# A change to a kernel

A Trainium2 kernel in raw Bass. Each change is traced through the code before it is run; then its result is given, and at the end why.

## The inputs

From the reference program:

~~~python
kernel_name = 'mk_xattn_ffn_d2_seqx_r4_af35d9'
~~~

The reference program's inputs, by name, type and shape:

~~~text
x: float32 [1, 2048, 256]
ctx_1024: float32 [1, 1601, 256]
mask_Bx1x1xS2_ff1: float32 [1, 1, 1, 1601]
mask_BxS2_bf0: bool [1, 1601]
L0_xattn_wq: float32 [256, 256]
L0_xattn_bq: float32 [256]
L0_xattn_wk: float32 [256, 256]
L0_xattn_bk: float32 [256]
L0_xattn_wv: float32 [256, 256]
L0_xattn_bv: float32 [256]
L0_xattn_wo: float32 [256, 256]
L0_xattn_bo: float32 [256]
L0_ffn_g_shared: float32 [256]
L0_ffn_W1_s: float32 [2, 256, 1024]
L0_ffn_b1_s: float32 [2, 1024]
L0_ffn_W2_s: float32 [2, 1024, 256]
L0_ffn_b2_s: float32 [2, 256]
L0_ffn_g_routed: float32 [256]
L0_ffn_W1_r: float32 [8, 256, 1024]
L0_ffn_b1_r: float32 [8, 1024]
L0_ffn_W2_r: float32 [8, 1024, 256]
L0_ffn_b2_r: float32 [8, 256]
L0_ffn_centroids: float32 [256, 8]
L1_xattn_Wq: float32 [256, 256]
L1_xattn_bq: float32 [256]
L1_xattn_Wk: float32 [256, 256]
L1_xattn_bk: float32 [256]
L1_xattn_Wv: float32 [256, 256]
L1_xattn_bv: float32 [256]
L1_xattn_Wo: float32 [256, 256]
L1_xattn_bo: float32 [256]
L1_ffn_theta: float32 [256, 256]
L1_ffn_phi: float32 [256, 256]
L1_ffn_theta_noise: float32 [256, 256]
L1_ffn_phi_noise: float32 [256, 256]
~~~

## The kernel

This version passes the check below. Parts that the changes do not touch are left out, as marked.

~~~python
import concourse.bass as bass
from concourse import mybir
from contextlib import ExitStack
F32 = mybir.dt.float32
BF16 = mybir.dt.bfloat16
F16 = mybir.dt.float16
U8 = mybir.dt.uint8
ALU = mybir.AluOpType
ACT = mybir.ActivationFunctionType
AX = mybir.AxisListType
P = 128
S = 2048
KV = 1601
D = 256
DH = D // P
H = 16
HD = D // H
NT = S // P
KT = (KV + P - 1) // P
KLAST = KV - (KT - 1) * P
CH = 512
NC = S // CH
TPC = CH // P
GROUP = 32
QH = P // GROUP
NQ = H // QH
UNITS = NC * NQ
PARTS = 2
PRODUCTS = ((0, 0), (0, 1), (1, 0))
HALF = P // 2
BLOCK_HEADS = P // HD
E_S, E_R = 2, 8
# ... lines 33 to 35 left out
KCH = [(n, min(CH, KV - n)) for n in range(0, KV, CH)]
BCH = [(n, CH) for n in range(0, KV - CH, CH)] + [(KV - 66, 66)]
# ... lines 38 to 40 left out
MASK_ROW = SHIFT_ROW + PARTS
STACK = MASK_ROW + PARTS
WSCALE = 64.0
# ... lines 44 to 48 left out
PIECE = DH * HID // 2
HPIECE = PIECE // 2
# ... lines 51 to 62 left out
FIRST_CUT = [sum(CUTS_OF[:u]) for u in range(UNITS + 1)]
# ... lines 64 to 69 left out
FILLS = 14
WARM = 24
# ... lines 72 to 87 stand in the diff
def m_of(t):
    return KLAST if t == KT - 1 else P
def side_pieces(layer):
    order = []
    for c in range(NC + 1):
        done, ahead = c >= 1, c + 1 < NC
        turns = [("turn", c + 1, 0), ("turn", c + 1, 1)] if ahead else []
# ... lines 95 to 105 stand in the diff
    for b in range(2):
        for j in range(QH):
            eng.dma_start(wo[GROUP * j + HD * b:GROUP * j + HD * (b + 1), :, :],
                          w.wo.rearrange("(i b j r) n -> b j r i n", i=DH, b=2, j=QH)[b, j]).then_inc(wo_loaded, 16)
    with nc.allow_non_contiguous_dma("a bias per row of values"):
        for b in range(2):
            for j in range(QH):
                eng.dma_start(bvp[GROUP * j + HD * b:GROUP * j + HD * (b + 1), :],
                              w.bv.rearrange("(i b j r) -> b j r i", i=DH, b=2, j=QH)[b, j]).then_inc(bv_loaded, 16)
def attention(nc, g, layer):
    w = g.attn[layer]
    first = layer == 0
    at = side_pieces(layer)
    with ExitStack() as es:
        sb = lambda name, shape, dt: es.enter_context(nc.sbuf_tensor(f"{name}_{layer}", shape, dt))
        sem = lambda name: nc.alloc_semaphore(name=f"{name}_{layer}")
        kraw = sb("kst", [P, H // 2, KV + 1], F32)
        kst = kraw[:].bitcast(F16)
        v = sb("v", [P, KT, NQ, QH, GROUP], F32)
        prob = sb("prob", [P, P_RING, QH, CH], F32)
# ... lines 126 to 154 left out
        flags = sb("flags", [1, 4], F32)
        warm = sb("warm", [1, 2], F32)
# ... lines 157 to 162 stand in the diff
            logit = sb("logit", [P, TPC, 2 * E_R], F32)
            more = sb("more", [P, 2 * CH], F32)
        qst = g.zone[:].bitcast(F16).rearrange("p (b i s) -> p b i s", b=Q_RING, i=2)[:, :, :, 0:CH]
        flat_prob = prob[:].rearrange("p b j s -> p (b j s)")
        ctx = flat_prob[:, 0:KT * D].rearrange("p (t d) -> p t d", d=D)
        wk = flat_prob[:, KT * D:KT * D + 2 * D].rearrange("p (c n) -> p c n", c=DH)
        wv = flat_prob[:, KT * D + 2 * D:KT * D + 4 * D].rearrange("p (c n) -> p c n", c=DH)
# ... lines 170 to 172 left out
        if not first:
            wk, wv, wq = (g.pre[:, n:n + 2 * D].rearrange("p (c n) -> p c n", c=DH) for n in (0, 2 * D, 9 * D))
# ... lines 175 to 185 left out
        osum = late[:, 2 * CH:3 * CH]
# ... lines 187 to 189 left out
        if first:
            piece = [late[:, 6 * CH:7 * CH], late[:, 7 * CH:8 * CH], more[:, 0:CH]]
# ... lines 192 to 196 left out
        else:
            power = late[:, 6 * CH:14 * CH].rearrange("p (t d) -> p t d", d=D)
            back0 = qraw[:].rearrange("p o r (n d) -> p (o r n) d", d=D)
            home = [back0] + [kraw[:, :, KV // 2 + 2 + c * D:KV // 2 + 2 + (c + 1) * D] for c in range(NC - 1)]
            back = g.ctxT[:].rearrange("p h k -> p (h k)")[:, 0:GATHERS * D].rearrange("p (n d) -> p n d", d=D)
        banks = g.banks
        score = [banks[:, 2 * i:2 * i + 2, :] for i in range(S_RING)]
# ... lines 204 to 209 stand in the diff
        tailbank = [score[0][:, 0, :], score[0][:, 1, :], score[1][:, 0, :], score[1][:, 1, :]]
        x_loaded = [sem(f"x_loaded{c}") for c in range(NC)]
# ... lines 212 to 214 left out
        prepared, sel_ready, v_cleared, mask_step, maskt_ready, heads_ready = (
            sem(n) for n in ("prepared", "sel_ready", "v_cleared", "mask_step", "maskt_ready", "heads_ready"))
        mask_stored, shift_stored, b_loaded, q_stored = (sem(n) for n in ("mask_stored", "shift_stored", "b_loaded", "q_stored"))
        shifts_loaded, m_shifted = sem("shifts_loaded"), sem("m_shifted")
        k_loaded = [sem(f"k_loaded{q}") for q in range(NQ)]
        q_loaded = [sem(f"q_loaded{b}") for b in range(Q_RING)]
        turned, untangled, projected, high_ready, k_split = (
            sem(n) for n in ("turned", "untangled", "projected", "high_ready", "k_split"))
        brow_ready, a_done, a_ready, product_ready, normed, sized = (
            sem(n) for n in ("brow_ready", "a_done", "a_ready", "product_ready", "normed", "sized"))
        widest_ready, flag_step, v_projected, v_ready = (
            sem(n) for n in ("widest_ready", "flag_step", "v_projected", "v_ready"))
# ... lines 227 to 232 stand in the diff
        side_done, side_free = sem("side_done"), sem("side_free")
        bo_added, ostat_step, ovar_ready, pool_step, orstd_ready, oscale_step = (
# ... lines 235 to 248 left out
        else:
# ... lines 250 to 253 left out
            tail_step, tail_high, squared = (sem(n) for n in ("tail_step", "tail_high", "squared"))
# ... lines 255 to 260 left out
        bounds = [("y", o, n) for o in range(DH) for n in range(len(BCH))]
# ... lines 262 to 267 left out
        NCT = DH * len(KCH) if first else 0
# ... lines 269 to 271 left out
        def lanes_of(a, s):
            return slice(HALF * a + s, HALF * a + SHIFT_ROW, len(K_STACK))
        def stack_rows(dram, part, quad, k0, k1):
            o, half = quad // 2, quad % 2
            rows = dram[part, o * P:(o + 1) * P, k0:k1]
            return rows.rearrange("(r t i a) k -> t a r i k", r=HD, t=2, a=2)[half]
# ... lines 278 to 284 stand in the diff
        def packed(c, i):
            return scratch[:] if i == 0 and c % 2 else hpk[:, i, :]
        def loads_of(u):
            b, n = u % Q_RING, u // Q_RING
            return Q_FIRST[b] + Q_LOADS * n if b < NQ else Q_LOADS * (n + 1)
        def sides_before(u):
            return sum(unit_of(*name) < u for name in at)
# ... lines 292 to 296 left out
        def beside(b):
            return v[:].rearrange("p t (i b) j n -> p t b i j n", b=2)[:, :, b, :, :, HD * (1 - b):HD * (2 - b)]
# ... lines 299 to 321 left out
        def _(sp):
# ... lines 323 to 330 left out
            def load_queries(u):
# ... lines 332 to 334 left out
                for s, part in enumerate(Q_STACK):
                    rows = stack_rows(g.q_dram, part, quad, c * CH, (c + 1) * CH)
                    for a in range(2):
                        sp.dma_start(qst[lanes_of(a, s), b, :, :], rows[a]).then_inc(q_loaded[b], 16)
            def load_shifts(u):
                b, c, quad = u % Q_RING, u // NQ, u % NQ
                rows = g.shift_dram[:, quad * QH:(quad + 1) * QH, c * CH:(c + 1) * CH].rearrange("p (i a) k -> a p i k", a=2)
                for a in range(2):
                    sp.dma_start(qst[HALF * a + SHIFT_ROW:HALF * a + STACK, b, :, :], rows[a]).then_inc(q_loaded[b], 16)
            def load_cut(k):
                e, q, half = piece_of(k)
                if q < DH:
                    src = g.w1_of(e)[q * P:(q + 1) * P, half * HPIECE:(half + 1) * HPIECE]
# ... lines 348 to 540 left out
        def _(pool):
            def clear_values():
# ... lines 543 to 553 stand in the diff
                nc.gpsimd.affine_select(out=g.ident[:], in_=g.ident[:], compare_op=ALU.not_equal, fill=1.0,
                                        base=0, pattern=[[-1, P]], channel_multiplier=1).then_inc(prepared, 1)
# ... lines 556 to 558 left out
                nc.gpsimd.affine_select(out=g.lane[:], in_=g.lane[:], compare_op=ALU.is_ge, fill=0.0, base=0,
                                        pattern=[[-GROUP, QH]], channel_multiplier=1).then_inc(sel_ready, 1)
                pool.wait_ge(sel_ready, 3)
                nc.gpsimd.affine_select(out=g.lane[:], in_=g.lane[:], compare_op=ALU.is_ge, fill=0.0, base=HD - 1,
                                        pattern=[[GROUP, QH]], channel_multiplier=-1).then_inc(sel_ready, 1)
# ... lines 564 to 678 left out
        def _(act):
# ... lines 680 to 687 left out
            def untangle_context(n):
                act.wait_ge(turned, n + 1)
                n0, wd = KCH[n // DH]
                nc.scalar.activation(g.ctxT[:, n % DH, n0:n0 + wd], turn[n % 2][:, 0:wd], ACT.Copy).then_inc(untangled, 1)
            def high_weights():
                loaded(wq_loaded, 32)
                nc.scalar.activation(wqp[:, 0], wq, ACT.Copy, scale=QSCALE).then_inc(wq_high, 1)
            def untangle_queries():
                for h in range(DH):
                    act.wait_ge(turned, NCT + h + 1)
                    nc.scalar.activation(xpT[:, 0, h, :], turn[h], ACT.Copy).then_inc(turn_high, 1)
            def high_part(kind, o, n):
                if job[kind, o, n] >= done_before:
                    act.wait_ge(projected, job[kind, o, n] + 1 - done_before)
                if kind == "k":
                    n0, wd = KCH[n]
                    dst, bias = kparts[:, o, 0, n0:n0 + wd], bqk[:, 1, o:o + 1]
                else:
                    wd = CH
                    dst, bias = qparts[:, o, 0, :], bqk[:, 0, o:o + 1]
                nc.scalar.activation(dst, pj[job[kind, o, n] % 3][:, 0:wd], ACT.Identity, bias=bias).then_inc(high_ready, 1)
# ... lines 709 to 719 stand in the diff
            loaded(b_loaded, 32)
            for n in range(len(KCH)):
# ... lines 722 to 729 left out
            def table_of_exponentials():
                nc.scalar.activation(warm[0:1, 0:1], bqk[0:1, 0, 0:1], ACT.Exp, scale=0.0)
            if first:
                act.wait_ge(k_split, len(KCH))
                load_keys(act, 0, range(2, len(K_STACK)))
# ... lines 735 to 741 stand in the diff
                    if t == KT - V_LATE:
                        table_of_exponentials()
                    values(t)
            else:
                for n in range(len(KCH)):
                    high_part("k", 1, n)
# ... lines 748 to 754 stand in the diff
                for t in range(V_BEFORE, V_BETWEEN):
                    values(t)
                for o in range(DH):
                    high_part("q", o, 0)
                act.wait_ge(q_split, 1)
                for s in range(len(Q_STACK)):
# ... lines 761 to 775 stand in the diff
                for k in range(EARLY * HT):
                    act.wait_ge(early_hidden, k + 1)
                    if k >= HB:
                        act.wait_ge(early_split, k - HB + 1)
                    for dst in (g.hid[:, k % HB, :], g.hh[:, k // HT, k % HT, :]):
                        nc.scalar.activation(dst, banks[:, HB + k % HB, :], ACT.Gelu, bias=g.b1[:, 0, k % HT:k % HT + 1],
                                             scale=1.0 / WSCALE).then_inc(early_gelu, 1)
            if not first:
                def root(a, b):
                    act.wait_ge(power_ready, b)
                    nc.scalar.activation(power[:, a:b, :], power[:, a:b, :], ACT.Sqrt, scale=1.0 / WSCALE ** 2).then_inc(rooted, 1)
# ... lines 787 to 801 left out
        def _(dve):
# ... lines 803 to 848 left out
            def low_part(kind, o, n):
                dve.wait_ge(high_ready, high[kind, o, n] + 1)
                if kind == "k":
                    n0, wd = KCH[n]
# ... lines 853 to 858 left out
            def bound_product(o, n):
                n0, wd = BCH[n]
# ... lines 861 to 875 left out
            if first:
# ... lines 877 to 886 left out
                nc.vector.tensor_scalar(g.lanes[:, 1:2], g.lanes[:, 0:1], -1.0, 1.0, ALU.mult, ALU.add).then_inc(prepared, 1)
                query_statistics(0)
            def mask_parts():
# ... lines 890 to 894 left out
                nc.vector.scalar_tensor_tensor(maskt[:], maskt[:], -1.0, maskt[:], ALU.mult, ALU.max).then_inc(mask_step, 1)
                dve.wait_ge(mask_step, 4)
                nc.vector.reduce_max(sizes[0:KT, 2:3], maskt[:], AX.X).then_inc(sized, 1)
            def bound_matrix():
                if first:
                    dve.wait_ge(heads_ready, 3)
                dve.wait_ge(a_done, 1)
# ... lines 902 to 907 stand in the diff
                for n in range(len(KCH)):
# ... lines 909 to 912 left out
                    low_part("k", 1, n)
# ... lines 914 to 921 stand in the diff
                for n in range(len(KCH)):
# ... lines 923 to 926 left out
                bound_matrix()
# ... lines 928 to 933 stand in the diff
                combine_tile(3)
# ... lines 935 to 1003 left out
            def take(name, c, i):
                dve.wait_ge(side_done, at[name, c, i] + 1)
                return side_bank(name, c, i)
            def invert_sums(sums, into, b, signal, n):
                blocks = sums.shape[1] // GROUP
                by_query = into.rearrange("p (n r) -> p n r", r=GROUP)
                nc.vector.transpose(into, sums).then_inc(signal, 1)
                dve.wait_ge(signal, n + 1)
                nc.vector.reciprocal(inverse[:, 0:blocks], by_query[:, :, HD * (1 - b)]).then_inc(signal, 1)
# ... lines 1013 to 1023 stand in the diff
                invert_sums(osum, spread, b, chain_step, 4 * u)
                nc.vector.scalar_tensor_tensor(osum if b else packed(c, i), osum, g.lanes[:, b:b + 1], spread,
                                               ALU.mult, ALU.mult).then_inc(chain_step, 1)
                dve.wait_ge(chain_step, 4 * u + 4)
                if b:
                    if u == 1:
                        dve.wait_ge(bv_loaded, 16 * 2 * QH)
                    nc.vector.scalar_tensor_tensor(packed(c, i), packed(c, i), bvp[:, i:i + 1], osum, ALU.add, ALU.add).then_inc(hpk_done, 1)
                    dve.wait_ge(hpk_done, 2 * c + i + 1)
            def cut(k):
                e, q, _ = piece_of(k)
                i = k % C_RING
                scale = gains[:, e // E_R, q:q + 1] if q < DH else WSCALE
# ... lines 1037 to 1060 left out
            def split_query(c, o):
                bank = take("query", c, o)
# ... lines 1063 to 1069 left out
            def add_projection(c, i):
                bank = take("out", c, i)
# ... lines 1072 to 1084 left out
            def out_normalise(c):
# ... lines 1086 to 1092 left out
                scale = oscale if first else orstd
# ... lines 1094 to 1102 left out
            def take_turned(c, h):
                bank = take("xturn", c, h)
# ... lines 1105 to 1109 left out
            def take_logits(c):
                bank = take("logit", c, 0)
# ... lines 1112 to 1118 left out
            def take_wave(c, i):
                bank = take("wave", c, i)
# ... lines 1121 to 1139 left out
            if first:
# ... lines 1141 to 1149 left out
                nc.vector.scalar_tensor_tensor(centp[:, :, 0, E_R:2 * E_R], g.cent[:], WSCALE, centp[:, :, 0, 0:E_R],
                                               ALU.mult, ALU.subtract).then_inc(cent_step, 1)
            for u in range(UNITS):
# ... lines 1153 to 1158 stand in the diff
                        query_statistics(c + 1)
# ... lines 1160 to 1165 stand in the diff
                    cuts(u, 1, 4)
                    if done:
                        add_projection(c - 1, 0)
                    cuts(u, 4, CUTS)
                if first and q == 1:
                    cuts(u, 0, 1)
                    if done:
# ... lines 1173 to 1191 left out
                if first and q == 3:
# ... lines 1193 to 1195 left out
                    if done:
# ... lines 1197 to 1199 left out
                if not first and q == 0:
                    if u == 0:
# ... lines 1202 to 1207 stand in the diff
                    if done and c + 2 < NC:
                        query_statistics(c + 2)
                    if done:
                        add_projection(c - 1, 0)
                if not first and q == 1:
                    if done:
# ... lines 1214 to 1221 left out
                if not first and q == 2:
# ... lines 1223 to 1229 left out
                    if done:
# ... lines 1231 to 1233 left out
                    if done and c + 2 < NC:
                        normalise(c + 2)
                if not first and q == 3:
                    if done:
# ... lines 1238 to 1248 stand in the diff
                    done += 1
                    invert_sums(osum[:, cols], spread[:, cols], 1, tail_step, done + 1)
                    nc.vector.scalar_tensor_tensor(osum[:, cols], osum[:, cols], g.lanes[:, 1:2], spread[:, cols],
                                                   ALU.mult, ALU.mult).then_inc(tail_step, 1)
                    dve.wait_ge(tail_step, done + 5)
                    done += 5
                    nc.vector.scalar_tensor_tensor(hpk[:, 1, cols], hpk[:, 1, cols], bvp[:, 1:2], osum[:, cols], ALU.add, ALU.add).then_inc(hpk_done, 1)
            def last_waves():
                for i in range(TPC):
                    n = (NC - 1) * TPC + i
                    dve.wait_ge(squared, i + 1)
                    nc.vector.tensor_tensor(power[:, n, :], square[i % 2][:, 0:D], square[i % 2][:, D:2 * D], ALU.add).then_inc(power_ready, 1)
# ... lines 1261 to 1297 left out
            split_early(3 * HB + 1, EARLY * HT)
        @block.tensor
# ... lines 1300 to 1307 stand in the diff
                    last.then_inc(turned, 1)
            def turn_ctx(n):
                pe.wait_ge(ctx_loaded[n // DH], 16)
                if n >= 2:
                    pe.wait_ge(untangled, n - 1)
                n0, wd = KCH[n // DH]
                for i in range((wd + P - 1) // P):
                    t = n0 // P + i
                    m = m_of(t)
                    last = nc.tensor.transpose(turn[n % 2][:, i * P:i * P + m], ctx[0:m, t, n % DH * P:(n % DH + 1) * P], g.ident[0:m, 0:m])
# ... lines 1318 to 1329 left out
            def project_keys(o, n):
                n0, wd = KCH[n]
                bank = claim(("k", o, n))
# ... lines 1333 to 1344 left out
            def bound_matrix():
                pe.wait_ge(wq_loaded if first else g.pre_loaded, 32 if first else PRE_LOADS)
                pe.wait_ge(brow_ready, 1)
                for o in range(DH):
                    cols = slice(o * P, (o + 1) * P)
# ... lines 1350 to 1353 left out
            def bound(o, n):
                n0, wd = BCH[n]
                bank = claim(("y", o, n))
# ... lines 1357 to 1366 left out
            if first:
                pe.wait_ge(prepared, 2)
# ... lines 1369 to 1373 left out
            for n in range(done_before, len(KCH)):
                if first:
# ... lines 1376 to 1378 left out
                    pe.wait_ge(untangled, DH * (n + 1))
                project_keys(0, n)
            if first:
                turn_x()
# ... lines 1383 to 1395 stand in the diff
                for o in range(DH):
                    project_queries(o)
                pe.wait_ge(a_ready, 1)
# ... lines 1399 to 1404 stand in the diff
                    if i:
                        norm(i - 1)
                    for t in rest[i * len(rest) // len(bounds):(i + 1) * len(rest) // len(bounds)]:
                        project_values(t)
                norm(len(bounds) - 1)
                for t in range(KT - V_LATE, KT):
# ... lines 1411 to 1416 stand in the diff
                pe.wait_ge(high_ready, high["k", DH - 1, len(KCH) - 1] + 1)
# ... lines 1418 to 1431 left out
                pe.wait_ge(untangled, DH)
# ... lines 1433 to 1440 left out
            if first:
# ... lines 1442 to 1447 stand in the diff
                    pe.wait_ge(m_xn, c * TPC)
# ... lines 1449 to 1458 left out
                with pe.Fori(0, H) as h:
                    with pe.Fori(0, NC) as c:
                        pe.wait_ge(m_loaded, h * (16 * M_LOADS) + 16 * M_LOADS)
                        pe.wait_ge(m_qloaded, h * (16 * M_QLOADS * NC) + c * (16 * M_QLOADS) + 16 * M_QLOADS)
                        for i in range(TPC):
                            pe.wait_ge(m_topped, h * NT + c * TPC + (i + 1))
                            for n0, wd in KCH:
                                last = nc.tensor.matmul(slow_score[i % 2][:, n0:n0 + wd], slow_qst[0:STACK, i * P:(i + 1) * P],
                                                        slow_kst[0:STACK, n0:n0 + wd], start=True, stop=True)
                            last.then_inc(m_scored, 1)
# ... lines 1469 to 1501 stand in the diff
                u, n = unit_of(name, c, i), at[name, c, i]
                if u < UNITS:
                    if u:
                        pe.wait_ge(out_read, u)
                    if n >= 2:
                        pe.wait_ge(side_free, n - 1)
                else:
                    pe.wait_ge(exp_done, UNITS * PAIRS)
                    pe.wait_ge(side_free, n - len(tailbank) + 1)
                return side_bank(name, c, i)
            def project_out(c, i, n, k):
                if n == 0 and k == 0:
                    begin("out", c, i)
                    if c == 0 and i == 0:
                        pe.wait_ge(wo_loaded, 16 * 2 * QH)
                    pe.wait_ge(hpk_done, 2 * (c + 1) + (i if c == NC - 1 and not first else 0))
                bank = side_bank("out", c, i)
# ... lines 1519 to 1522 left out
            def turn_tokens(name, c, h, source):
                bank = begin(name, c, h)
# ... lines 1525 to 1534 left out
            def logits(c):
                bank = begin("logit", c, 0)
# ... lines 1537 to 1544 left out
            def wave(c, i, h):
# ... lines 1546 to 1549 left out
                    last = nc.tensor.matmul(side_bank("wave", c, i), xpT[:, b, h, i * P:(i + 1) * P], g.wave[:, a, h, :],
                                            start=(h == 0 and k == 0), stop=(h == DH - 1 and k == len(PRODUCTS) - 1))
# ... lines 1552 to 1554 left out
            def plan(c, q):
                ahead, done = c + 1 < NC, c >= 1
                turns = [("turn", c + 1, 0), ("turn", c + 1, 1)] if ahead else []
                outs = [("out", c - 1, i, n, k) for i in range(DH) for n in range(2) for k in range(DH)] if done else []
                asked = [("query", c + 1, o, k) for o in range(DH) for k in range(DH)] if ahead else []
                back = [("xturn", c - 1, 0), ("xturn", c - 1, 1)] if done else []
                waves = [("wave", c - 1, i, h) for i in range(TPC) for h in range(DH)] if done and not first else []
                logit = [("logit", c - 1)] if done and first else []
                if first:
                    pieces = (outs[0:4], outs[4:8] + turns, asked[0:2] + back, asked[2:4] + logit)[q]
                else:
                    pieces = (turns + outs[0:4], outs[4:8] + asked[0:2], asked[2:4] + back + waves[0:2], waves[2:8])[q]
                times = SIDES_AT[layer][q]
                if not first and not done:
# ... lines 1569 to 1576 stand in the diff
                    turn_tokens(name, c, at_piece[0], xn)
                if name == "out":
                    project_out(c, *at_piece)
                if name == "query":
                    query(c, *at_piece)
                if name == "xturn":
                    if at_piece[0] == 0:
                        pe.wait_ge(on_ready, TPC * (c + 1))
                    turn_tokens(name, c, at_piece[0], on)
                if name == "logit":
                    logits(c)
                if name == "wave":
                    wave(c, *at_piece)
            for G in range(S_RING):
                scores(G)
            pe.wait_ge(v_ready, KT)
# ... lines 1593 to 1604 stand in the diff
            outputs(UNITS - 1, KT - 1)
            def hidden_ahead(a, b):
                for k in range(a, b if first else a):
                    if k == 0:
                        pe.wait_ge(exp_done, UNITS * PAIRS)
                        pe.wait_ge(side_free, sides_before(UNITS))
# ... lines 1611 to 1613 left out
                    if k == 2:
                        pe.wait_ge(out_read, UNITS)
# ... lines 1616 to 1652 left out
def experts(nc, g):
    UNITS = E_S * NC
# ... lines 1655 to 1663 left out
    with ExitStack() as es:
        sb = lambda name, shape, dt: es.enter_context(nc.sbuf_tensor(f"{name}_d", shape, dt))
        sem = lambda name: es.enter_context(nc.semaphore(f"{name}_d"))
# ... lines 1667 to 1670 left out
        turns = sb("turns", [P, DH, 2, D], F32)
        xs = sb("xs", [P, SUB, 2 * D], F16)
        before = sb("before", [P, (g.pre_at - nc.sbuf_base) // 4], F32)
        kept = sb("kept", [P, 11 * D], F32)
        rows = sb("rows", [P, NT, 2, D], F16)
        lower = sb("lower", [P, E_R, E_R], F32)
        earlier = sb("earlier", [P, P], F32)
# ... lines 1678 to 1713 left out
        exp_done, sines_ready, sines_split = sem("exp_done"), sem("sines_ready"), sem("sines_split")
# ... lines 1715 to 2083 left out
def program(nc, a, out):
# ... lines 2085 to 2091 left out
        w.wq, w.wk, w.wv, w.wo = (a[f"L{layer}_xattn_{n}"] for n in names)
# ... lines 2093 to 2099 left out
    g.k_dram = nc.dram_tensor("k_parts", [PARTS, D, KV], F16).ap()
    g.q_dram = nc.dram_tensor("q_parts", [PARTS, D, S], F16).ap()
    g.shift_dram = nc.dram_tensor("shift_parts", [2 * PARTS, H, S], F16).ap()
    g.mask_dram = nc.dram_tensor("mask_parts", [2 * PARTS, KV], F16).ap()
    g.w_dram = nc.dram_tensor("weight_parts", [NE, 4, P, 2 * PIECE], F16).ap()
# ... lines 2105 to 2111 left out
        sb = lambda name, shape, dt: es.enter_context(nc.sbuf_tensor(name, shape, dt))
# ... lines 2113 to 2117 left out
        g.banks = es.enter_context(nc.psum_tensor("banks", [P, BANKS, CH], F32))
# ... lines 2119 to 2124 left out
        g.lanes = sb("lanes", [P, 2], F32)
# ... lines 2126 to 2128 left out
        g.ctxT = sb("ctxT", [P, DH, KV], F32)
# ... lines 2130 to 2137 left out
        wide, pairs = 4 * 2 * PIECE * 2, (H // 2 - 2) * (KV + 1) * 4 - PARTS * DH * 2 * D * 2
# ... lines 2139 to 2149 left out
        g.wave = sb("wave", [P, PARTS, DH, 2 * D], F16)
# ... lines 2151 to 2181 left out
~~~

## The check

Each version is built for the chip and then run in the instruction-level simulator with its race detector on. The run must end, and the outputs must be finite and agree with the reference within bounds. A version can fail by a data race, a semaphore race, a deadlock, NaN or inf, wrong values, a read of memory that it has not written, or a refusal by the build. The simulator fills memory that was never written with NaN and refuses most reads of bytes that still belong to an earlier tile.

## Change 1, to the kernel above

~~~diff
--- before.py
+++ after.py
@@ -72,16 +72,18 @@
 LN_EPS = 1e-5
 RMS_EPS = float(2.0 ** -23)
 ROUND = 1.5 * 2.0 ** 23
-PAIRS = 2 * KT
+PAIRS = 2 * (KT - 1) + 1
+PACKED = PAIRS - 1
 S_RING = 2
 BANKS = 8
 P_RING = 3
 Q_RING = 5
 GATHERS = 2 * TPC
 FIRST_GATHERS = 2
-SIDES_AT = [((6, 7, 9, 10), (2, 3, 5, 6, 8, 9), (2, 4, 6, 8), (2, 4, 6)),
-            ((2, 4, 6, 7, 9, 10), (2, 4, 5, 7, 9, 10), (2, 4, 6, 8, 10, 11), (2, 4, 5, 7, 8, 10))]
-LATE_AT = ((), (7, 9), (2, 4, 6, 8), ())
+LAST_AT = 2
+SIDES_AT = [((6, 7, 9, 10), (3, 4, 6, 7, 9, 10), (3, 5, 7, 9), (4, 6, 8)),
+            ((3, 5, 7, 8, 10, 11), (3, 5, 6, 8, 10, 11), (3, 5, 7, 8, 10, 11), (3, 5, 6, 8, 9, 11))]
+LATE_AT = ((), (7, 9), (3, 5, 7, 9), ())
 TWO_PI = 6.283185307179586
 class Core:
     pass
@@ -95,11 +97,16 @@
         outs = [("out", c - 1, 0), ("out", c - 1, 1)] if done else []
         asked = [("query", c + 1, 0), ("query", c + 1, 1)] if ahead else []
         back = [("xturn", c - 1, 0), ("xturn", c - 1, 1)] if done else []
+        lasts = [[("last", c, q)] if c < NC else [] for q in range(NQ)]
+        waves = [("wave", c - 1, i) for i in range(TPC)] if done else []
         if layer == 0:
-            order += outs + turns + asked[:1] + back + asked[1:] + ([("logit", c - 1, 0)] if done else [])
+            order += lasts[0] + outs[:1] + lasts[1] + outs[1:] + turns + lasts[2] + asked[:1] + back
+            order += lasts[3] + asked[1:] + ([("logit", c - 1, 0)] if done else [])
+        elif c == 0:
+            order += lasts[0] + lasts[1] + turns + lasts[2] + asked + lasts[3]
         else:
-            order += turns + outs if c >= 1 else outs + turns
-            order += asked + back + ([("wave", c - 1, i) for i in range(TPC)] if done else [])
+            order += lasts[0] + turns + outs[:1] + lasts[1] + outs[1:] + asked[:1]
+            order += lasts[2] + asked[1:] + back + waves[:1] + lasts[3] + waves[1:]
     return {name: n for n, name in enumerate(order)}
 def load_projection(nc, eng, w, wo, bo, bvp, wo_loaded, bo_loaded, bv_loaded):
     eng.dma_start(bo[:], w.bo.rearrange("(a n) -> a n", a=1).broadcast_to([P, D])).then_inc(bo_loaded, 16)
@@ -157,6 +164,8 @@
         top = sb("top", [P, 2, NT], F32)
         topparts = sb("topparts", [P, PARTS, NT], F16)
         inverse = sb("inverse", [P, CH // GROUP], F32)
+        lastexp = sb("lastexp", [P, CH // GROUP], F32)
+        vlast = sb("vlast", [P, DH, 2], F32)
         if first:
             gains = sb("gains", [P, 2, DH], F32)
             centp = sb("centp", [P, DH, 2, 2 * E_R], F16)
@@ -204,6 +213,7 @@
         outp = [banks[:, 2 * S_RING + 2 * i:2 * S_RING + 2 * i + 2, :] for i in range(2)]
         project = [banks[:, BANKS - 2 + i, :] for i in range(2)]
         turn = [score[0][:, 0, :], score[0][:, 1, :]]
+        lastp = turn[0][:, 0:2 * DH].rearrange("p (i b) -> p i b", i=DH)
         pj = [banks[:, 2 + i, :] for i in range(3)]
         nrm = banks[:, 5, :]
         slow_score = [banks[:, 4 * i:4 * i + 4, :].rearrange("p b s -> p (b s)") for i in range(2)]
@@ -227,6 +237,8 @@
         stat_step, var_ready, rstd_ready, xn_ready, q_split = (
             sem(n) for n in ("stat_step", "var_ready", "rstd_ready", "xn_ready", "q_split"))
         scores_done, exp_done, pv_done = sem("scores_done"), sem("exp_done"), sem("pv_done")
+        last_projected, last_ready, last_exp, last_spread = (
+            sem(n) for n in ("last_projected", "last_ready", "last_exp", "last_spread"))
         wo_loaded, bv_loaded, bo_loaded = ((sem("wo_loaded"), sem("bv_loaded"), sem("bo_loaded")) if first
                                            else (g.wo_loaded, g.bv_loaded, g.bo_loaded))
         half_read, out_read, chain_step, hpk_done = sem("half_read"), sem("out_read"), sem("chain_step"), sem("hpk_done")
@@ -278,7 +290,13 @@
         def unit_of(name, c, i):
             return {"out": NQ * (c + 1) + i, "turn": NQ * (c - 1) + (first or c == 1), "query": NQ * (c - 1) + (2 if c == 1 and not first else 1 + i + first),
                     "xturn": NQ * (c + 1) + 2,
-                    "logit": NQ * (c + 1) + 3, "wave": NQ * (c + 1) + 2 + min(i, 1)}[name]
+                    "logit": NQ * (c + 1) + 3, "wave": NQ * (c + 1) + 2 + min(i, 1), "last": NQ * c + i}[name]
+        def packed_half(j):
+            return j % 2 if j < 2 else 1 - j % 2
+        def last_tile(a, j):
+            return KT - 1 if a == packed_half(j) else KT - 2
+        def exps_before(u, t):
+            return PAIRS * u + 2 * t
         def side_bank(name, c, i):
             u = unit_of(name, c, i)
             return outp[(u + 1) % 2][:, at[name, c, i] % 2, :] if u < UNITS else tailbank[at[name, c, i] % len(tailbank)]
@@ -543,11 +561,6 @@
                 for b in range(2):
                     nc.gpsimd.memset(beside(b), 1.0).then_inc(v_cleared, 1)
                 pool.wait_ge(v_cleared, 2)
-                nc.gpsimd.memset(v[HALF:P, KT - 1], 0.0).then_inc(v_cleared, 1)
-                for b in range(2):
-                    pool.wait_ge(v_cleared, 3 + b)
-                    nc.gpsimd.memset(beside(b)[HALF:KLAST, KT - 1:KT], 1.0).then_inc(v_cleared, 1)
-                pool.wait_ge(v_cleared, 5)
             if first:
                 nc.gpsimd.memset(g.ident[:], 0.0).then_inc(prepared, 1)
                 pool.wait_ge(prepared, 1)
@@ -709,11 +722,10 @@
             def loaded(signal, count):
                 act.wait_ge(signal if first else g.pre_loaded, count if first else PRE_LOADS)
             def values(t):
-                m = m_of(t)
                 act.wait_ge(v_projected, t + 1)
                 for b in range(2):
-                    src = project[t % 2][0:m, 0:D].rearrange("p (i b j r) -> p b i j r", i=2, b=2, j=QH)[:, b]
-                    dst = v[0:m, t, :, :, :].rearrange("p (i b) j n -> p b i j n", b=2)[:, b, :, :, HD * b:HD * (b + 1)]
+                    src = project[t % 2][:, 0:D].rearrange("p (i b j r) -> p b i j r", i=2, b=2, j=QH)[:, b]
+                    dst = v[:, t, :, :, :].rearrange("p (i b) j n -> p b i j n", b=2)[:, b, :, :, HD * b:HD * (b + 1)]
                     ins = nc.scalar.activation(dst, src, ACT.Copy)
                     if b:
                         ins.then_inc(v_ready, 1)
@@ -735,7 +747,7 @@
                 untangle_queries()
                 for n in range(len(KCH)):
                     high_part("k", 1, n)
-                act.wait_ge(v_cleared, 5)
+                act.wait_ge(v_cleared, 2)
                 for o in range(DH):
                     high_part("q", o, 0)
                 for t in range(V_MORE[layer], KT):
@@ -748,7 +760,7 @@
                 act.wait_ge(k_split, len(KCH))
                 load_keys(act, 0, range(2, len(K_STACK)))
                 table_of_exponentials()
-                act.wait_ge(v_cleared, 5)
+                act.wait_ge(v_cleared, 2)
                 for t in range(V_BEFORE):
                     values(t)
                 untangle_queries()
@@ -761,15 +773,21 @@
                     load_first_queries(act, 0, s, range(2, QH))
                 for t in range(V_BETWEEN, KT):
                     values(t)
+            def last_exponentials(u):
+                act.wait_ge(side_free, at["last", u // NQ, u % NQ] + 1)
+                nc.scalar.activation(lastexp[:], osum.rearrange("p (n r) -> p n r", r=GROUP)[:, :, 0], ACT.Exp, scale=0.25).then_inc(last_exp, 1)
             act.wait_ge(v_ready, KT)
             for u in range(UNITS):
                 for n in range(PAIRS):
-                    G, t, m = u * PAIRS + n, u * KT + n // 2, m_of(n // 2)
+                    G, t = u * PAIRS + n, u * KT + n // 2
                     act.wait_ge(scores_done, G + 1)
                     if n % 2 == 0 and t >= P_RING:
                         act.wait_ge(pv_done, t - P_RING + 1)
-                    nc.scalar.activation(prob[0:m, t % P_RING, 2 * (n % 2):2 * (n % 2) + 2, :],
-                                         score[G % S_RING][0:m, :, :], ACT.Exp, scale=0.25).then_inc(exp_done, 1)
+                    nc.scalar.activation(prob[:, t % P_RING, 2 * (n % 2):2 * (n % 2) + 2, :],
+                                         score[G % S_RING], ACT.Exp, scale=0.25).then_inc(exp_done, 1)
+                    if u and n == 0:
+                        last_exponentials(u - 1)
+            last_exponentials(UNITS - 1)
             if first:
                 act.wait_ge(g.b1_loaded, 16)
                 nc.scalar.activation(g.b1[0:1, 1, 0:1], g.b1[0:1, 0, 0:1], ACT.Gelu)
@@ -902,6 +920,14 @@
                 nc.vector.reduce_max(sizes[:, 3:4], nrm[:, 0:D], AX.X).then_inc(sized, 1)
                 nc.vector.tensor_tensor(amat[:], nrm[:, 0:D].rearrange("p (o n) -> p o n", o=DH),
                                         g.ownhead[:].unsqueeze(1).broadcast_to([P, DH, P]), ALU.mult).then_inc(a_ready, 1)
+            def last_values():
+                dve.wait_ge(last_projected, 1)
+                if first:
+                    dve.wait_ge(prepared, 4)
+                for i in range(DH):
+                    for b in range(2):
+                        nc.vector.scalar_tensor_tensor(vlast[:, i, b:b + 1], lastp[:, i, b:b + 1], g.lanes[:, b:b + 1], g.lanes[:, 1 - b:2 - b],
+                                                       ALU.mult, ALU.add).then_inc(last_ready, 1)
             def first_preparations():
                 mask_parts()
                 normalise(0)
@@ -914,8 +940,10 @@
                 bound_matrix()
                 for name in queries:
                     low_part(*name)
-                for _, o, n in bounds:
+                for i, (_, o, n) in enumerate(bounds):
                     bound_product(o, n)
+                    if i == 2:
+                        last_values()
                     if n == len(BCH) - 1:
                         largest(o)
             def later_preparations():
@@ -928,6 +956,7 @@
                 combine_tile(0)
                 split_weights()
                 combine_tile(1)
+                last_values()
                 combine_tile(2)
                 for n in range(2):
                     bound_product(0, n)
@@ -1013,11 +1042,20 @@
                 dve.wait_ge(signal, n + 2)
                 nc.vector.transpose(into, inverse[:, 0:blocks].unsqueeze(2).broadcast_to([P, blocks, GROUP])).then_inc(signal, 1)
                 dve.wait_ge(signal, n + 3)
+            def take_last(u):
+                bank = take("last", u // NQ, u % NQ)
+                nc.vector.transpose(osum, bank).then_inc(side_free, 1)
+            def spread_last(u):
+                dve.wait_ge(last_exp, u + 1)
+                nc.vector.transpose(osum, lastexp[:].unsqueeze(2).broadcast_to([P, CH // GROUP, GROUP])).then_inc(last_spread, 1)
+                dve.wait_ge(last_spread, u + 1)
             def finish(u):
                 c, q = u // NQ, u % NQ
                 i, b = q // 2, q % 2
+                spread_last(u)
                 dve.wait_ge(pv_done, KT * (u + 1))
-                nc.vector.tensor_copy(osum, outp[u % 2][:, 0, :]).then_inc(half_read, 1)
+                nc.vector.scalar_tensor_tensor(osum, osum, vlast[:, i, b:b + 1], outp[u % 2][:, 0, :],
+                                               ALU.mult, ALU.add).then_inc(half_read, 1)
                 dve.wait_ge(half_read, u + 1)
                 nc.vector.tensor_tensor(osum, osum, outp[u % 2][:, 1, :], ALU.add).then_inc(out_read, 1)
                 dve.wait_ge(out_read, u + 1)
@@ -1153,6 +1191,7 @@
                 c, q = u // NQ, u % NQ
                 if u:
                     finish(u - 1)
+                    take_last(u)
                 ahead, done = c + 1 < NC, c >= 1
                 if first and q == 0:
                     if ahead:
@@ -1160,6 +1199,7 @@
                     if u == 0:
                         normalise(c + 1)
                         claim_late()
+                        take_last(0)
                     cuts(u, 0, 1)
                     if ahead and u:
                         normalise(c + 1)
@@ -1202,6 +1242,7 @@
                         query_statistics(c + 1)
                         normalise(c + 1)
                         claim_late()
+                        take_last(0)
                     if done and ahead:
                         untangle(c + 1, 0)
                         untangle(c + 1, 1)
@@ -1238,11 +1279,13 @@
                         for i in range(1, TPC):
                             take_wave(c - 1, i)
             def finish_halves():
+                spread_last(UNITS - 1)
                 dve.wait_ge(pv_done, KT * UNITS)
                 done = 0
                 for i in range(2):
                     cols = slice(i * D, (i + 1) * D)
-                    nc.vector.tensor_copy(osum[:, cols], outp[(UNITS - 1) % 2][:, 0, cols]).then_inc(tail_step, 1)
+                    nc.vector.scalar_tensor_tensor(osum[:, cols], osum[:, cols], vlast[:, 1, 1:2], outp[(UNITS - 1) % 2][:, 0, cols],
+                                                   ALU.mult, ALU.add).then_inc(tail_step, 1)
                     dve.wait_ge(tail_step, done + 1)
                     nc.vector.tensor_tensor(osum[:, cols], osum[:, cols], outp[(UNITS - 1) % 2][:, 1, cols], ALU.add).then_inc(tail_step, 1)
                     dve.wait_ge(tail_step, done + 2)
@@ -1300,8 +1343,7 @@
         def _(pe):
             def turn_x():
                 pe.wait_ge(xn_ready, TPC)
-                if first:
-                    pe.wait_ge(untangled, NCT)
+                pe.wait_ge(untangled if first else last_ready, NCT if first else 2 * DH)
                 for h in range(DH):
                     for i in range(TPC):
                         last = nc.tensor.transpose(turn[h][:, i * P:(i + 1) * P], xn[:, i, h * P:(h + 1) * P], g.ident[:])
@@ -1383,13 +1425,27 @@
             for n in range(len(KCH)):
                 project_keys(1, n)
             def project_values(t):
-                m = m_of(t)
                 if t >= 2:
                     pe.wait_ge(v_ready, t - 1)
                 for h in range(DH):
-                    last = nc.tensor.matmul(project[t % 2][0:m, 0:D], g.ctxT[:, h, t * P:t * P + m], wv[:, h, :],
-                                            start=(h == 0), stop=(h == DH - 1))
+                    if t < KT - 1:
+                        last = nc.tensor.matmul(project[t % 2][:, 0:D], g.ctxT[:, h, t * P:(t + 1) * P], wv[:, h, :],
+                                                start=(h == 0), stop=(h == DH - 1))
+                    else:
+                        for a in range(2):
+                            last = nc.tensor.matmul(project[t % 2][HALF * a:HALF * (a + 1), 0:D], g.ctxT[:, h, t * P:t * P + HALF], wv[:, h, :],
+                                                    start=(h == 0), stop=(h == DH - 1), tile_position=(0, HALF * a))
                 last.then_inc(v_projected, 1)
+            def project_last_value():
+                for i in range(DH):
+                    for b in range(2):
+                        for j in range(QH):
+                            n0 = i * P + b * HALF + (j - b) * HD
+                            for c in range(DH):
+                                last = nc.tensor.matmul(lastp[GROUP * j:GROUP * (j + 1), i, b:b + 1], wv[:, c, n0:n0 + GROUP],
+                                                        g.ctxT[:, c, KV - 1:KV], start=(c == 0), stop=(c == DH - 1),
+                                                        tile_position=(0, GROUP * j))
+                last.then_inc(last_projected, 1)
             def first_products():
                 pe.wait_ge(untangled, NCT + DH)
                 pe.wait_ge(wq_split, 1)
@@ -1399,6 +1455,7 @@
                 pe.wait_ge(high_ready, high["k", DH - 1, len(KCH) - 1] + 1)
                 pe.wait_ge(heads_ready, 3)
                 pe.wait_ge(wv_loaded, 16)
+                project_last_value()
                 rest = range(V_MORE[layer], KT - V_LATE)
                 for i, (_, o, n) in enumerate(bounds):
                     bound(o, n)
@@ -1411,6 +1468,7 @@
                     project_values(t)
             def later_products():
                 half = len(BCH)
+                project_last_value()
                 for t in range(2):
                     project_values(t)
                 pe.wait_ge(a_ready, 1)
@@ -1442,6 +1500,7 @@
                 first_products()
             else:
                 later_products()
+            pe.wait_ge(last_ready, 2 * DH)
             with safe_is_off(pe):
                 pe.wait_ge(v_ready, KT)
                 with pe.Fori(1, NC) as c:
@@ -1469,33 +1528,53 @@
                 pe.wait_ge(m_shifted, 16 * 2 * NQ)
             def scores(G):
                 u, n = G // PAIRS, G % PAIRS
-                q, t, m = u % NQ, n // 2, m_of(n // 2)
+                q, t = u % NQ, n // 2
                 if G >= S_RING:
                     pe.wait_ge(exp_done, G - S_RING + 1)
                 if n == 0:
                     pe.wait_ge(q_loaded[u % Q_RING], 16 * loads_of(u))
                     if u < NQ:
                         pe.wait_ge(k_loaded[q], 16 * K_LOADS)
-                for j in range(0, m, GROUP):
-                    wide = min(GROUP, m - j)
-                    for a in range(2):
-                        stack = slice(HALF * a, HALF * a + STACK)
-                        last = nc.tensor.matmul(score[G % S_RING][j:j + wide, a, :], kst[stack, 2 * q + n % 2, t * P + j:t * P + j + wide],
-                                                qst[stack, u % Q_RING, n % 2, :], start=True, stop=True,
-                                                tile_position=(HALF * a, j))
+                if n < PACKED:
+                    for j in range(0, P, GROUP):
+                        for a in range(2):
+                            stack = slice(HALF * a, HALF * a + STACK)
+                            last = nc.tensor.matmul(score[G % S_RING][j:j + GROUP, a, :], kst[stack, 2 * q + n % 2, t * P + j:t * P + j + GROUP],
+                                                    qst[stack, u % Q_RING, n % 2, :], start=True, stop=True,
+                                                    tile_position=(HALF * a, j))
+                else:
+                    for k in range(0, HALF, GROUP):
+                        for j in range(QH):
+                            a, i = j % 2, j // 2
+                            stack, row = slice(HALF * a, HALF * a + STACK), HALF * packed_half(j) + k
+                            last = nc.tensor.matmul(score[G % S_RING][row:row + GROUP, i, :], kst[stack, 2 * q + i, t * P + k:t * P + k + GROUP],
+                                                    qst[stack, u % Q_RING, i, :], start=True, stop=True,
+                                                    tile_position=(HALF * a, row))
                 last.then_inc(scores_done, 1)
+            def last_scores(c, q):
+                u = NQ * c + q
+                bank = begin("last", c, q)
+                for j in range(QH):
+                    a, i = j % 2, j // 2
+                    stack = slice(HALF * a, HALF * a + STACK)
+                    last = nc.tensor.matmul(bank[GROUP * j:GROUP * (j + 1), :], kst[stack, 2 * q + i, KV - 1:KV].broadcast_to([STACK, GROUP]),
+                                            qst[stack, u % Q_RING, i, :], start=True, stop=True, tile_position=(HALF * a, GROUP * j))
+                last.then_inc(side_done, 1)
             def outputs(u, t):
                 if t == 0:
                     if u >= 2:
                         pe.wait_ge(out_read, u - 1)
                     if sides_before(u):
                         pe.wait_ge(side_free, sides_before(u))
-                pe.wait_ge(exp_done, 2 * (u * KT + t) + 2)
+                pe.wait_ge(exp_done, exps_before(u, t) + (2 if t < KT - 1 else 1))
                 for a in range(2):
                     rows = slice(HALF * a, HALF * (a + 1))
                     for j in range(QH):
+                        if t == KT - 1 and a != packed_half(j):
+                            continue
                         last = nc.tensor.matmul(outp[u % 2][GROUP * j:GROUP * (j + 1), a, :], v[rows, t, u % NQ, j, :],
-                                                prob[rows, (u * KT + t) % P_RING, j, :], start=(t == 0), stop=(t == KT - 1),
+                                                prob[rows, (u * KT + t) % P_RING, j if t < KT - 1 else j // 2, :],
+                                                start=(t == 0), stop=(t == last_tile(a, j)),
                                                 tile_position=(HALF * a, GROUP * j))
                 last.then_inc(pv_done, 1)
             def begin(name, c, i):
@@ -1569,8 +1648,10 @@
                     pieces, times = ([], turns, asked, [])[q], LATE_AT[q]
                 elif not done or q == 0:
                     times = times[len(times) - len(pieces):]
-                return {t: piece for t, piece in zip(times, pieces)}
+                return {LAST_AT: ("last", c, q), **{t: piece for t, piece in zip(times, pieces)}}
             def side(name, c, *at_piece):
+                if name == "last":
+                    last_scores(c, *at_piece)
                 if name == "turn":
                     if at_piece[0] == 0:
                         pe.wait_ge(xn_ready, TPC * (c + 1))
@@ -1593,12 +1674,12 @@
             for u in range(UNITS):
                 pieces = plan(u // NQ, u % NQ)
                 for t in range(KT):
-                    G = 2 * (u * KT + t) + S_RING
+                    G = exps_before(u, t) + S_RING
                     if G < UNITS * PAIRS:
                         scores(G)
                     if u or t:
                         outputs((u * KT + t - 1) // KT, (t - 1) % KT)
-                    if G + 1 < UNITS * PAIRS:
+                    if t < KT - 1 and G + 1 < UNITS * PAIRS:
                         scores(G + 1)
                     if t in pieces:
                         side(*pieces[t])
~~~

### Trace

1. Hunks in order.
- Constants: KV=1601, KT=13, KLAST=65; `PAIRS` 26→25, `PACKED`=24, new side times, `LAST_AT`=2.
- `side_pieces`: adds `("last", c, q)` names.
- New SBUF `lastexp` [128,16] and `vlast` [128,2,2]; PSUM view `lastp` (bank 0, 4 columns); four semaphores per layer.
- `unit_of`, `packed_half`, `last_tile`, `exps_before`.
- Pool: row 65.. clearing of `v` removed; waits 5→2.
- ACT: `values` on 128 rows, `last_exponentials`, full-height exponentials.
- DVE: `last_values`, `take_last`, `spread_last`, `finish`, `finish_halves`.
- PE: `turn_x` wait, `project_values` tail, `project_last_value`, `scores`, `last_scores`, `outputs`, `plan`, main loop.

2. Are all score indices issued once, in order? Prologue issues 0,1. At u=0: t=0 gives 2,3; t=11 gives 24,25; t=12 gives 26 only. At u=1, t=0: 25+2=27, 28. Last: u=15, t=11 gives 399; 400 is excluded. The sequence has no gap or repeat, and ACT runs `u * PAIRS + n` over the same 400.

3. Packed tile. Halves for j=0..3 are 0,1,1,0. j=0 writes bank i=0 rows 0–63; j=1 bank 0 rows 64–127; j=2 bank 1 rows 64–127; j=3 bank 1 rows 0–63. All 128 rows of both banks are written before ACT reads `score[G % S_RING]`, so there is no stale read. Keys are columns 1536..1599; key 1600 is left to the last path. Stack half j%2 and plane 2q+j//2 match the ordinary j=2·(n%2)+a.

4. Consumer. ACT puts n=24 into `prob[:, slot, 0:2, :]`; `outputs` reads `j // 2` on rows of half `packed_half(j)`. The exp wait is 25u+24+1, the last exponential of the unit. Stop flags: half a of head j stops at t=12 if packed, else at 11, matching the skipped matmul. The final matmul issued at t=12 is a=1, j=2 and carries `pv_done`. The Trainium skill's tensor engine page says matmuls complete in program order, so one increment suffices.

5. `v` at t=12. `project_values` writes rows 0–63 and 64–127 from the same 64 context columns, at column positions 0 and 64. Starts per half clear only their own quadrants, and h=1 adds. ACT copies 128 rows. The ones columns come from `nc.gpsimd.memset(beside(b), 1.0)` over every row; the cleared and refilled half is gone and no remaining row needs zero. Waits on `v_cleared` at 2 match two memsets.

6. Last value. n0 = 128i + 64b + 16(j−b): minimum 0, at b=1,j=0 48, maximum 224+32=256. Row 32j+16b+r receives column 128i+64b+16j+r, the layout of `values`. `vlast` is value·lane + other lane: the value on its rows, 1.0 on the sum rows. Each c=0 start clears bits of finished groups, never data.

7. Is bank 0 free then? Layer 0: `pe.wait_ge(untangled, NCT + DH)` precedes, and the next writer is behind `pe.wait_ge(last_ready, 2 * DH)`. Layer 1: `turn_x` now waits for `last_ready` 4. The preceding layer's readers and the transition between layers are in lines left out. `prepared` reaching 4 also rests partly on unseen increments; the visible ones are two on Pool plus the DVE lane write.

8. Can the preparation deadlock? Layer 0: BCH has 3+1=4 entries, so 8 bounds; DVE does `last_values` after bound index 2, while PE issued `project_last_value` before bound 0. Layer 1: PE issues it first in `later_products`, ahead of waiting for anything of `last_ready`. DVE reaches it after `combine_tile(1)`. No printed line closes a cycle.

9. Side order. Layer 0, c=1: q0 last, out0; q1 last, out1, turns; q2 last, query0, back; q3 last, query1, logit. This equals the `order` lines. Layer 1, c=0: `LATE_AT` gives last0, last1, turns, last2, asked, last3. Layer 1, c=2: turns, out0; out1, query0; query1, back, wave0; waves 1–3. All agree. Lengths: 6,6,6,6 pieces against six times each; no time equals 2, so no dictionary key is overwritten. For c=NC no last is added.

10. Side bank and DVE order. `begin` for unit u uses `outp[(u+1)%2]` after `out_read` u. u=0: bank 6 was `project[0]`, covered by `v_ready` KT. DVE takes last(u) directly after `finish(u-1)`, before the unit's other sides, and last(0) after `claim_late()`.

11. Does the added chain cycle? PE at (u, t=2) waits for `out_read` u. DVE `finish(u-1)` needs `last_exp` u, which ACT issues after exp 25u. That exp needs scores 25u (issued at u−1, t=11) and `pv_done` 13u−2 (outputs(u−1,11), issued at u−1, t=12). Its `side_free` need is take_last(u−1), already done in the DVE's loop u−1. `pv_done` 13u comes from outputs(u−1,12) at (u, t=0). All precede t=2. For u=15 the trailing `last_exponentials(UNITS - 1)` serves the end.

12. `osum` and `lastexp`. take_last writes `osum`; ACT reads after `side_free`; spread_last overwrites after `last_exp`; `finish` reads after `last_spread`. The next take_last follows the `chain_step` or `hpk_done` wait on osum's final reader. ACT rewrites `lastexp` only after a take issued behind `last_spread`. Other users of `late` at 2·CH are not visible.

13. Arithmetic. Blocks of 32: osum[32j+r, 32n+x] is head j's score for query 32n+r, equal for all x. The second transpose spreads it back along rows. Then e·`vlast` + bank 0 adds the numerator on value rows and e on sum rows. The exponential scale 0.25 and shift and mask rows match the main path.

14. Legality. The new `scalar_tensor_tensor` has one PSUM tensor and SBUF scalars; all start at partition 0. A transpose reading fp32 PSUM: the Trainium skill does not say it is barred. The stationary `broadcast_to([STACK, GROUP])` is a zero free-dimension step, with partitions still from dim 0.

15. Do row tiles collide? In `last_scores`, tiles 0 and 64 alternate within one bank, at quadrants 0,1,2,3. In packed scores, j=0 and j=1 share bank 0 at rows 0 and 64. The skill's PSUM page quotes AWS against different row tiles in one bank, while the measured error is for the same bank × quadrant. Within each of these calls no quadrant is shared by two row tiles, so the measured case is not met inside a call; across calls the `exp_done` and `out_read` waits order the writes, and the vendor's stricter sentence leaves a residue.

16. Query slot reuse: last_scores of u is issued at t=2, before score 25u+24 at t=11, so any wait on a unit's final score covers it. The SP waits themselves are left out. Space grows by 80 bytes, semaphores by 8; neither total can be formed.

17. Weighing: no failing line was found. The riskiest new access is two row tiles in one PSUM bank within one call, closed by the disjoint quadrants of `tile_position=(HALF * a, GROUP * j)`. Next is `osum` reuse, closed by `dve.wait_ge(last_exp, u + 1)`. The forecast is that the version passes.

Verdict before the run: it passes the check (chance of passing: 77 in 100).

### Result

The version passed the check. It also gave the right result on a Trainium2 chip.

## Why change 1 passed

A near version failed with a data race:

~~~text
PsumBankConflict: PSUM bank conflict (core 0): DVE READ(banks) and the earlier PE WRITE(banks) both use PSUM bank 6, partitions 0-31, and nothing orders them: the earlier instruction is PE instruction #135 and engine DVE is only synchronized with PE instructions through #132.
Prior Instruction I-3685 :  PE Matmult out=[dt.float32@banks_set+3072:[[4096, 128], [1, 256]]] in=[dt.float32@prob_0_set+4096:[[6144, 128], [1, 256]], dt.float32@ctxT_set+1857:[[3202, 128], [1, 128]]] start_tensor_calc=False stop_tensor_calc=True tile_size=(128, 128) tile_position=(0, 0)  update:S[v_projected_0]++1
[cut]
~~~

From that version to this one:

~~~diff
--- before.py
+++ after.py
@@ -213,6 +213,6 @@
         outp = [banks[:, 2 * S_RING + 2 * i:2 * S_RING + 2 * i + 2, :] for i in range(2)]
         project = [banks[:, BANKS - 2 + i, :] for i in range(2)]
-        lastp = project[0][:, D:D + 2 * DH].rearrange("p (i b) -> p i b", i=DH)
         turn = [score[0][:, 0, :], score[0][:, 1, :]]
+        lastp = turn[0][:, 0:2 * DH].rearrange("p (i b) -> p i b", i=DH)
         pj = [banks[:, 2 + i, :] for i in range(3)]
         nrm = banks[:, 5, :]
@@ -1344,6 +1344,5 @@
             def turn_x():
                 pe.wait_ge(xn_ready, TPC)
-                if first:
-                    pe.wait_ge(untangled, NCT)
+                pe.wait_ge(untangled if first else last_ready, NCT if first else 2 * DH)
                 for h in range(DH):
                     for i in range(TPC):
@@ -1502,4 +1501,5 @@
             else:
                 later_products()
+            pe.wait_ge(last_ready, 2 * DH)
             with safe_is_off(pe):
                 pe.wait_ge(v_ready, KT)
@@ -1555,6 +1555,4 @@
                 u = NQ * c + q
                 bank = begin("last", c, q)
-                if u == 0:
-                    pe.wait_ge(last_ready, 2 * DH)
                 for j in range(QH):
                     a, i = j % 2, j // 2
~~~

The four `lastp` columns wait in PSUM until the DVE reads them in `last_values()`, and the PE continues meanwhile.

In the near version they were columns D to D+3 of `project[0]`, bank 6. The message pairs a DVE read with the PE write at `banks_set+3072`, which updates `v_projected_0`. Its operand `ctxT_set+1857` is 1601+256, so it is the h=1 matmul of `project_values(2)`. That call waits for `v_ready`, an ACT semaphore, and nothing orders it after the DVE read. The columns are disjoint, but both accesses use bank 6, partitions 0-31. The rule, from the message and the PSUM page, goes by bank and quadrant, not by address.

Now `lastp` lies in `turn[0]`, bank 0. Value projections use banks 6 and 7, `pj` banks 2 to 4, `nrm` bank 5. In layer 0 `pe.wait_ge(untangled, NCT + DH)` stands before the `lastp` write. The printed ACT reads of the context turns raise `untangled`; the printed ACT reads in `untangle_queries` raise `turn_high` instead, and the lines that add the last DH counts of `untangled` are left out. The next printed writers of bank 0 are held: in layer 1 `turn_x` waits for `last_ready` at `2 * DH`, and in both layers `pe.wait_ge(last_ready, 2 * DH)` stands before the slow path and the scores. A version with bank 0 but without those waits was not run.

The trace in hindsight. The forecast was right. Step 7 decided it, by asking whether bank 0 is free and naming the `last_ready` waits; the final weighing ranked other accesses as riskiest.

Step 11 is false: "`pv_done` 13u−2 (outputs(u−1,11), issued at u−1, t=12)". The count reaches 13(u−1)+t+1, so 13u−2 comes from outputs(u−1,10), issued at t=11. The chain stays acyclic.

Steps 7, 8, 12 and 16 rest partly on left-out lines: the change of layer, the fourth `prepared`, the place of `turn_x` in layer 1, other users of `late`, the SP waits. The pass settles these for the simulator. The right result on the chip supports the PSUM transpose read of step 14 and the row tiles in disjoint quadrants of step 15.

To carry over. When a small result is parked in PSUM for another engine, list every access to that bank and quadrant by an engine other than the reader, reads and disjoint columns included, and find the wait or draining barrier that orders it with the reader; a wait does so on the semaphore of whichever of the two comes first, or on that of an engine that has itself waited for it, directly or through others; a wait on a different engine that has not waited for it does not order them.
